# A change to a kernel

A Trainium2 kernel in raw Bass. Each change is traced through the code before it is run; then its result is given, and at the end why.

## The inputs

From the reference program:

~~~python
kernel_name = 'mk_seq_preln_d1_jaxref_r4_7a8758'
~~~

The reference program's inputs, by name, type and shape:

~~~text
L0_attn_x_bld: float32 [2, 2048, 256]
L0_attn_Wq: float32 [256, 16, 64]
L0_attn_Wkv_down: float32 [256, 64]
L0_attn_Wk_up: float32 [64, 16, 64]
L0_attn_Wv_up: float32 [64, 16, 64]
L0_attn_Wout: float32 [16, 64, 256]
L0_ffn_router_W: float32 [2, 256, 6]
L0_ffn_router_b: float32 [2, 6]
L0_ffn_gate_bias: float32 [2, 6]
L0_ffn_exp_Wup: float32 [6, 256, 256]
L0_ffn_exp_bup: float32 [6, 256]
L0_ffn_exp_Wg: float32 [6, 256, 256]
L0_ffn_exp_bg: float32 [6, 256]
L0_ffn_exp_Wdown: float32 [6, 256, 256]
L0_ffn_exp_bdown: float32 [6, 256]
L0_ffn_share_Wup: float32 [256, 512]
L0_ffn_share_bup: float32 [512]
L0_ffn_share_Wg: float32 [256, 256]
L0_ffn_share_bg: float32 [256]
L0_ffn_share_Wdown: float32 [256, 256]
L0_ffn_share_bdown: float32 [256]
L0_ffn_norm_w: float32 [2, 256]
~~~

## The kernel

This version passes the check below. Parts that the changes do not touch are left out, as marked.

~~~python
from contextlib import ExitStack
import numpy as np
import concourse.bass as bass
from concourse import mybir
F32 = mybir.dt.float32
F32R = mybir.dt.float32r
BF16 = mybir.dt.bfloat16
ALU = mybir.AluOpType
ACT = mybir.ActivationFunctionType
AX = mybir.AxisListType
P = 128
B, L, D = 2, 2048, 256
H, HD, LD = 16, 64, 64
# ... lines 14 to 17 left out
BLK = 512
TPB = BLK // P
QB = L // BLK
KT = L // P
PAIRS = H // 2
NBLK = B * QB
SCALE = float(HD) ** -0.5
MASK = -1.0e30
LN_EPS, RMS_EPS = 1e-5, 1e-6
DMA = 16
# ... lines 28 to 33 stand in the diff
def clear_semaphores(nc, sems):
    for s in sems:
        nc.sync.sem_clear(s)
    nc.all_engine_barrier()
def build_weights(nc, T, w):
    with ExitStack() as ctx:
        def sb(name, shape, dt=F32):
            return ctx.enter_context(nc.sbuf_tensor(name, shape, dt))
        names = ["loaded", "zeroed", "made", "m_ready", "n_ready", "hi_done", "consts", "lo_done"]
        S = {n: ctx.enter_context(nc.semaphore("w_" + n)) for n in names}
        wq = sb("wq", [HD, H, D])
        wk = sb("wk", [HD, H, LD])
        wv = sb("wv", [HD, H, LD])
        wo = sb("wo", [HD, H, D])
        wd = sb("wd", [P, DT, LD])
        mask_f = sb("mask_f", [P, 2, P])
        ps = T["ps"]
        with nc.Block() as block:
            @block.sync
            def _(sp):
                sp.dma_start(wq[:, :, :], w["wqT"].rearrange("h k d -> k h d")).then_inc(S["loaded"], DMA)
                sp.dma_start(wk[:, :, :], w["wkT"].rearrange("h k c -> k h c")).then_inc(S["loaded"], DMA)
                sp.dma_start(wv[:, :, :], w["wvT"].rearrange("h k c -> k h c")).then_inc(S["loaded"], DMA)
                sp.dma_start(wo[:, :, :], w["wout"].rearrange("h k d -> k h d")).then_inc(S["loaded"], DMA)
                sp.dma_start(wd[:, :, :], w["wdown"].rearrange("(t p) c -> p t c", p=P)).then_inc(S["loaded"], DMA)
            @block.gpsimd
            def _(pool):
                pool.memset(T["ident"][:, :], 0.0).then_inc(S["zeroed"], 1)
                pool.memset(mask_f[:, :, :], 0.0).then_inc(S["zeroed"], 1)
                pool.memset(T["minus_half"][:, :], -0.5).then_inc(S["zeroed"], 1)
                pool.wait_ge(S["zeroed"], 3)
                pool.affine_select(out=T["ident"][:, :], in_=T["ident"][:, :], compare_op=ALU.not_equal, fill=1.0,
# ... lines 66 to 70 left out
            def _(pe):
                pe.wait_ge(S["loaded"], 5 * DMA)
                for dt in range(DT):
                    for h in range(H):
                        mm = pe.matmul(ps[:, 2 * dt + h // 8, (h % 8) * LD:(h % 8 + 1) * LD],
                                       wq[:, h, dt * P:(dt + 1) * P], wk[:, h, :], start=True, stop=True)
                mm.then_inc(S["m_ready"], 1)
                for h in range(H):
                    half, pr = h % 2, h // 2
                    mm = pe.matmul(ps[half * LD:(half + 1) * LD, 4 + pr // 2, (pr % 2) * D:(pr % 2 + 1) * D],
# ... lines 81 to 83 left out
            def _(act):
                act.wait_ge(S["m_ready"], 1)
                for dt in range(DT):
                    for b2 in range(2):
                        act.activation(T["m_hi"][:, 4 * b2:4 * b2 + 4, dt, :], ps[:, 2 * dt + b2, :].rearrange(
                            "p (a c) -> p a c", c=P), ACT.Copy, scale=SCALE).then_inc(S["hi_done"], 1)
                act.wait_ge(S["n_ready"], 1)
                for b2 in range(4):
                    act.activation(T["n_hi"][:, 2 * b2:2 * b2 + 2, :], ps[:, 4 + b2, :].rearrange(
                        "p (a c) -> p a c", c=D), ACT.Copy).then_inc(S["hi_done"], 1)
                for half in range(2):
                    act.activation(T["wd_hi"][:, :, half * LD:(half + 1) * LD], wd[:, :, :],
                                   ACT.Copy).then_inc(S["hi_done"], 1)
            @block.vector
            def _(dve):
                dve.wait_ge(S["made"], 3)
                dve.tensor_copy(T["ident_r"][:, :], T["ident"][:, :]).then_inc(S["consts"], 1)
                dve.tensor_copy(T["mask_kq"][:, :], mask_f[:, 0, :]).then_inc(S["consts"], 1)
                dve.tensor_copy(T["mask_qk"][:, :], mask_f[:, 1, :]).then_inc(S["consts"], 1)
                n = 0
                for dt in range(DT):
                    for b2 in range(2):
                        n += 1
                        dve.wait_ge(S["hi_done"], n)
                        dve.scalar_tensor_tensor(
                            out=T["m_lo"][:, 4 * b2:4 * b2 + 4, dt, :],
                            in0=ps[:, 2 * dt + b2, :].rearrange("p (a c) -> p a c", c=P), scalar=SCALE,
                            in1=f32(T["m_hi"][:, 4 * b2:4 * b2 + 4, dt, :]),
                            op0=ALU.mult, op1=ALU.subtract).then_inc(S["lo_done"], 1)
                for b2 in range(4):
                    n += 1
                    dve.wait_ge(S["hi_done"], n)
                    dve.tensor_tensor(T["n_lo"][:, 2 * b2:2 * b2 + 2, :],
                                      ps[:, 4 + b2, :].rearrange("p (a c) -> p a c", c=D),
                                      f32(T["n_hi"][:, 2 * b2:2 * b2 + 2, :]), ALU.subtract).then_inc(S["lo_done"], 1)
                for half in range(2):
                    n += 1
                    dve.wait_ge(S["hi_done"], n)
                    dve.tensor_tensor(T["wd_lo"][:, :, half * LD:(half + 1) * LD], wd[:, :, :],
                                      f32(T["wd_hi"][:, :, half * LD:(half + 1) * LD]),
                                      ALU.subtract).then_inc(S["lo_done"], 1)
        clear_semaphores(nc, S.values())
def build_latents(nc, T, x_seq):
    with ExitStack() as ctx:
        def sb(name, shape, dt=F32):
            return ctx.enter_context(nc.sbuf_tensor(name, shape, dt))
        names = [f"loaded{g}" for g in range(QB)] + ["stats", "mean", "var", "rstd", "normed", "turned", "x_hi", "x_lo",
                 "lat", "k_hi", "lat_copied", "k_lo", "lat_turned", "v_hi", "v_lo", "filled"]
        S = {n: ctx.enter_context(nc.semaphore("l_" + n)) for n in names}
# ... lines 133 to 138 left out
        lat = sb("llat", [LD, L])
        ps, xh, xl, kh, kl, va, vc = (T[k] for k in ("ps", "xt_hi", "xt_lo", "k_hi", "k_lo", "v_hi", "v_lo"))
        x_v = x_seq.rearrange("(t p) d -> p t d", p=P)
        with nc.Block() as block:
            @block.sync
            def _(sp):
                for g in range(QB):
                    sp.dma_start(x[:, TPB * g:TPB * (g + 1), :],
                                 x_v[:, TPB * g:TPB * (g + 1), :]).then_inc(S[f"loaded{g}"], DMA)
            @block.gpsimd
            def _(pool):
                pool.memset(f32(kl[LD:LD + 1, :]), 1.0).then_inc(S["filled"], 1)
                pool.wait_ge(S["filled"], 1)
                pool.memset(f32(va[:, :, LD:P]), 1.0).then_inc(S["filled"], 1)
                pool.memset(f32(vc[:, :, LD:P]), 0.0).then_inc(S["filled"], 1)
                for g in range(QB):
# ... lines 155 to 158 left out
                    pool.tensor_tensor(rs[:, ts, :], ve[:, ts, :], T["minus_half"][:, 0:TPB, None],
                                       ALU.pow).then_inc(S["rstd"], 1)
            @block.vector
            def _(dve):
                def norm(g):
                    dve.wait_ge(S[f"loaded{g}"], DMA)
# ... lines 165 to 170 left out
                    for t in range(TPB * g, TPB * (g + 1)):
                        dve.tensor_scalar(xn[:, t, :], x[:, t, :], mv[:, t, 0:1], rs[:, t, :],
                                          ALU.subtract, ALU.mult).then_inc(S["normed"], 1)
                def split_x(g):
                    for dt in range(DT):
                        dve.wait_ge(S["x_hi"], DT * g + dt + 1)
                        o = (slice(None), dt, slice(BLK * g, BLK * (g + 1)))
                        dve.tensor_tensor(xl[o], ps[:, 2 * (g % 2) + dt, :], f32(xh[o]), ALU.subtract).then_inc(S["x_lo"], 1)
                def split_k(g):
                    c = slice(BLK * g, BLK * (g + 1))
                    dve.wait_ge(S["lat_copied"], g + 1)
                    dve.tensor_tensor(kl[0:LD, c], lat[:, c], f32(kh[0:LD, c]), ALU.subtract).then_inc(S["k_lo"], 1)
                def split_v(g):
                    dve.wait_ge(S["v_hi"], g + 1)
                    o = (slice(None), slice(TPB * g, TPB * (g + 1)), slice(0, LD))
                    dve.tensor_tensor(vc[o], ps[:, 6 + g % 2, 0:TPB * LD].rearrange("p (t c) -> p t c", c=LD),
                                      f32(va[o]), ALU.subtract).then_inc(S["v_lo"], 1)
                norm(0)
                for g in range(QB):
                    if g + 1 < QB:
# ... lines 191 to 195 left out
            def _(pe):
                def turn(g):
                    pe.wait_ge(S["normed"], TPB * (g + 1))
                    if g >= 2:
                        pe.wait_ge(S["x_lo"], DT * (g - 1))
                    for dt in range(DT):
                        for j in range(TPB):
                            mm = pe.transpose(ps[:, 2 * (g % 2) + dt, j * P:(j + 1) * P],
                                              xn[:, TPB * g + j, dt * P:(dt + 1) * P], T["ident"][:, :])
                    mm.then_inc(S["turned"], 1)
                def latents(g):
                    c = slice(BLK * g, BLK * (g + 1))
# ... lines 208 to 211 left out
                    for n, (a, m, dt) in enumerate(terms):
                        mm = pe.matmul(ps[:, 4 + g % 2, :], T[a][:, dt, :], m[:, dt, c],
                                       start=n == 0, stop=n == len(terms) - 1)
                    mm.then_inc(S["lat"], 1)
                def turn_latents(g):
# ... lines 217 to 219 left out
                    for j in range(TPB):
                        t = TPB * g + j
                        mm = pe.transpose(ps[:, 6 + g % 2, j * LD:(j + 1) * LD], lat[:, t * P:(t + 1) * P],
                                          T["ident"][0:LD, 0:LD])
                    mm.then_inc(S["lat_turned"], 1)
                turn(0)
                for g in range(QB):
                    if g + 1 < QB:
                        turn(g + 1)
# ... lines 229 to 231 left out
            def _(act):
                for g in range(QB):
                    c = slice(BLK * g, BLK * (g + 1))
                    act.wait_ge(S["turned"], g + 1)
                    for dt in range(DT):
                        act.activation(xh[:, dt, c], ps[:, 2 * (g % 2) + dt, :], ACT.Copy).then_inc(S["x_hi"], 1)
                    act.wait_ge(S["lat"], g + 1)
                    act.activation(kh[:, c], ps[:, 4 + g % 2, :], ACT.Copy).then_inc(S["k_hi"], 1)
                    act.activation(lat[:, c], ps[0:LD, 4 + g % 2, :], ACT.Copy).then_inc(S["lat_copied"], 1)
                    act.wait_ge(S["lat_turned"], g + 1)
                    act.activation(va[:, TPB * g:TPB * (g + 1), 0:LD],
                                   ps[:, 6 + g % 2, 0:TPB * LD].rearrange("p (t c) -> p t c", c=LD),
                                   ACT.Copy).then_inc(S["v_hi"], 1)
        clear_semaphores(nc, S.values())
BANK_JOBS = [(1, "row", 0, 3), (5, "row", 1, 0), (8, "proj", 2, 0), (13, "row", 1, 1), (16, "proj", 2, 1),
# ... lines 247 to 250 left out
FIRST_SPLITS = 7
ON_DVE = [s % 3 == 0 for s in range(2 * STEPS)]
DVE_LOS, POOL_LOS = sum(ON_DVE), 2 * STEPS - sum(ON_DVE)
def los_before(s, on_dve):
    return sum(1 for t in range(s) if ON_DVE[t] == on_dve)
def same_bank_before(s):
# ... lines 257 to 263 stand in the diff
        names = ["staged",
                 "max_scored",
                 "max_read",
                 "part_max",
                 "neg_max",
                 "bank_made",
                 "bank_read",
                 "q_hi", "q_lo", "q_copy",
                 "scored",
                 "probs",
# ... lines 274 to 282 stand in the diff
        stage_lo = sb("stage_lo", [P, DT, P], F32R)
        q_raw = sb("q_raw", [P, L])
        qa = [sb(f"q_parts{i}", [P, L], F32R) for i in range(2)]
        qc = [sb(f"q_row{i}", [LD + 1, L], F32R) for i in range(2)]
        pr = sb("pr", [P, 4, BLK])
        ph = sb("ph", [P, 4, BLK], F32R)
        pl = sb("pl", [P, 4, BLK], F32R)
# ... lines 290 to 297 stand in the diff
            kept = [j for j in BANK_JOBS if not (last and j[2] == 2)]
            return [(n, j) for n, j in enumerate(kept) if j[0] == s]
        def splits_at(s, last):
            kept = [j for j in SPLITS if not (last and j[1] >= 2)]
            return [(n, j) for n, j in enumerate(kept) if j[0] == s]
        def row_job(head, qb, last):
            kept = [j for j in BANK_JOBS if not (last and j[2] == 2)]
            at = [n for n, j in enumerate(kept) if j[1:] == ("row", head, qb)]
            if at:
                return at[0] + 1
            at = [n for n, j in enumerate(BANK_JOBS) if j[1:] == ("row", head + 2, qb)]
            return at[0] + 1 - len(BANK_JOBS)
        FIRST_JOBS = QB + FIRST_ROWS
        NJOBS, NSPLITS = len(BANK_JOBS), len(SPLITS)
        def turns(eng, turn):
            turn(0, True, False)
# ... lines 314 to 319 stand in the diff
            if head == 1:
                return (QB, None) if first else (FIRST_JOBS + NJOBS * (p - 1) + jobs[0] + 1, 2 * STEPS * p)
            return read, 2 * STEPS * p + STEPS * (head - 2) + block_end(qb) + 1
        def wait_lo(eng, p, s):
            if s < 0:
                p, s = p - 1, s + 2 * STEPS
# ... lines 326 to 329 left out
        def make_lo(eng, p, s, first, sem):
            qb, kt = SCORE_STEPS[s % STEPS]
            w = BLK - P * max(0, kt - TPB * qb)
            eng.wait_ge(S["probs_hi"], 2 * STEPS * p + s + 1)
            if not (first and s < 4):
                eng.wait_ge(S["latent_used"], 2 * STEPS * p + s - 3)
            eng.tensor_tensor(pl[:, s % 4, 0:w], pr[:, s % 4, 0:w], f32(ph[:, s % 4, 0:w]),
                              ALU.subtract).then_inc(sem, 1)
        with nc.Block() as block:
            @block.sync
            def _(sp):
                def stage(pair, projected):
                    if projected is not None:
# ... lines 343 to 366 stand in the diff
                    pe.wait_ge(S["staged"], 2 * DMA * (pair + 1))
                    pe.wait_ge(S["bank_read"], job)
                    c = slice(BLK * qb, BLK * (qb + 1))
                    terms = [(a, m, dt) for a, m in ((stage_hi, xh), (stage_hi, xl), (stage_lo, xh)) for dt in range(DT)]
                    for n, (a, m, dt) in enumerate(terms):
                        mm = pe.matmul(ps[:, BANK, :], a[:, dt, :], m[:, dt, c], start=n == 0, stop=n == len(terms) - 1)
                    mm.then_inc(S["bank_made"], 1)
                def row(qb, block_no, job):
                    pe.wait_ge(S["neg_max"], block_no + 1)
                    pe.wait_ge(S["bank_read"], job)
                    for j in range(TPB):
                        mm = pe.transpose(ps[0:LD + 1, BANK, j * P:(j + 1) * P], neg[:, qb % 2, j, :], T["ident"][:, :])
                    mm.then_inc(S["bank_made"], 1)
                def max_scores(half, m, split_no, n, first=False):
# ... lines 381 to 384 left out
                    if not first:
                        pe.wait_ge(S["max_read"], n - 1)
                    w = BLK if c < i // TPB else P * (i % TPB + 1)
                    diag = c == i // TPB
                    mm = pe.matmul(ps[:, MAX_BANK + m % 2, 0:w], qa[half][:, i * P:(i + 1) * P],
                                   kh[:, c * BLK:c * BLK + w], start=True, stop=not diag)
                    if diag:
                        mm = pe.matmul(ps[:, MAX_BANK + m % 2, w - P:w], T["ident_r"][:, :], T["mask_qk"][:, :],
                                       start=False, stop=True)
                    mm.then_inc(S["max_scored"], 1)
                def scores(half, m, s, p, first, last):
# ... lines 396 to 400 left out
                    if not (first and s < 3):
                        pe.wait_ge(S["probs_hi"], 2 * STEPS * p + same_bank_before(s) + 1)
                    out = ps[:, SCORE_BANK + s % 3, 0:BLK - off]
                    q = slice(BLK * qb + off, BLK * (qb + 1))
# ... lines 405 to 407 left out
                    mm = pe.matmul(out, kl[0:LD + 1, k], qc[half][:, q], start=False, stop=not diag)
                    if diag:
                        mm = pe.matmul(out[:, 0:P], T["ident_r"][:, :], T["mask_kq"][:, :], start=False, stop=True)
                    mm.then_inc(S["scored"], 1)
                def use_latents(p, s):
                    half, m = s // STEPS, s % STEPS
                    qb, kt = SCORE_STEPS[m]
                    off = P * max(0, kt - TPB * qb)
                    pe.wait_ge(S["probs_hi"], 2 * STEPS * p + s + 1)
                    if ON_DVE[s]:
                        pe.wait_ge(S["lo_dve"], DVE_LOS * p + los_before(s + 1, True))
                    else:
                        pe.wait_ge(S["lo_pool"], POOL_LOS * p + los_before(s + 1, False))
# ... lines 421 to 427 stand in the diff
                    pe.matmul(out, va[:, kt, :], ph[:, b, 0:w], start=kt == 0, stop=False)
                    pe.matmul(out, vc[:, kt, :], ph[:, b, 0:w], start=False, stop=False)
                    pe.matmul(out, va[:, kt, :], pl[:, b, 0:w], start=False,
                              stop=kt == TPB * (qb + 1) - 1).then_inc(S["latent_used"], 1)
                def turn(p, first, last):
                    for s in range(2 * STEPS):
                        half, m = s // STEPS, s % STEPS
                        if not (last and half == 1):
                            split_no = 8 * p + 4 * (half + 1) + MAX_STEPS[m][0] // TPB
                            max_scores(1 - half, m, split_no, STEPS + 2 * STEPS * p + s)
                        for n, (_, kind, head, qb) in jobs_at(s, last):
                            job = FIRST_JOBS + NJOBS * p + n
                            if kind == "row":
                                row(qb, 8 * p + 4 * head + qb, job)
                            else:
                                project(p + 1, qb, job)
                        scores(half, m, s, p, first, last)
                        if s >= LAG:
                            use_latents(p, s - LAG)
                        elif not first:
                            use_latents(p - 1, 2 * STEPS + s - LAG)
                for qb in range(QB):
                    project(0, qb, qb)
                for m in range(STEPS):
                    max_scores(0, m, MAX_STEPS[m][0] // TPB, m, first=m < 2)
                    for qb in range(FIRST_ROWS):
                        if m == block_end(qb) + 2:
                            row(qb, qb, QB + qb)
                turns(pe, turn)
                for s in range(2 * STEPS - LAG, 2 * STEPS):
                    use_latents(PAIRS - 1, s)
            @block.scalar
            def _(act):
                def read_queries(pair, qb, job, first=False):
                    act.wait_ge(S["bank_made"], job + 1)
                    if not first:
# ... lines 464 to 466 left out
                    act.activation(q_raw[:, BLK * qb:BLK * (qb + 1)], ps[:, BANK, :], ACT.Copy).then_inc(S["bank_read"], 1)
                def read_row(half, qb, job):
                    act.wait_ge(S["bank_made"], job + 1)
                    act.activation(qc[half][LD:LD + 1, BLK * qb:BLK * (qb + 1)], ps[LD:LD + 1, BANK, :],
                                   ACT.Copy).then_inc(S["bank_read"], 1)
                def copy_queries(half, qb, read, scored):
                    if read is not None:
                        act.wait_ge(S["bank_read"], read)
                    if scored is not None:
# ... lines 476 to 483 stand in the diff
                        src = ps[:, SCORE_BANK + s % 3, 0:w]
                        if not (first and s < 4):
                            wait_lo(act, p, s - 4)
                        act.activation(pr[:, s % 4, 0:w], src, ACT.Exp).then_inc(S["probs"], 1)
                        if not (first and s < 4):
                            act.wait_ge(S["latent_used"], 2 * STEPS * p + s - 3)
                        act.activation(ph[:, s % 4, 0:w], src, ACT.Exp).then_inc(S["probs_hi"], 1)
                        for n, (_, kind, head, jqb) in jobs_at(s, last):
                            job = FIRST_JOBS + NJOBS * p + n
                            if kind == "row":
                                read_row(head % 2, jqb, job)
                            else:
                                read_queries(p + 1, jqb, job)
                        for n, (_, head, jqb) in splits_at(s, last):
                            copy_queries(head % 2, jqb, *split_waits(p, head, jqb, first))
                for qb in range(QB):
                    read_queries(0, qb, qb, first=True)
                for n in range(FIRST_SPLITS):
                    copy_queries(n // QB, n % QB, n % QB + 1, None)
# ... lines 503 to 508 stand in the diff
                    if los is not None:
                        pool.wait_ge(S["lo_pool"], los)
                    c = slice(BLK * qb, BLK * (qb + 1))
                    hi, lo = slice(half * LD, (half + 1) * LD), slice((1 - half) * LD, (2 - half) * LD)
                    pool.wait_ge(S["q_hi"], no + 1)
                    pool.tensor_tensor(qa[half][lo, c], q_raw[hi, c], f32(qa[half][hi, c]),
                                       ALU.subtract).then_inc(S["q_lo"], 1)
                    pool.wait_ge(S["q_lo"], no + 1)
                def turn(p, first, last):
                    for s in range(2 * STEPS):
                        if not ON_DVE[s]:
                            make_lo(pool, p, s, first, S["lo_pool"])
                        for n, (_, head, qb) in splits_at(s, last):
                            split_lo(head % 2, qb, FIRST_SPLITS + NSPLITS * p + n,
                                     POOL_LOS * p + los_before(s + 1, False))
                for n in range(FIRST_SPLITS):
                    split_lo(n // QB, n % QB, n)
                turns(pool, turn)
            @block.vector
            def _(dve):
                def split_hi(half, qb, read, scored):
                    dve.wait_ge(S["bank_read"], read)
                    if scored is not None:
                        dve.wait_ge(S["scored"], scored)
# ... lines 533 to 551 stand in the diff
                        if not (last and half == 1):
                            qb = MAX_STEPS[m][0] // TPB
                            h2, q2 = (half + 1, qb - 2) if qb >= 2 else (half, qb + 2)
                            kept = [j for j in BANK_JOBS if not (last and j[2] == 2)]
                            at = [k for k, j in enumerate(kept) if j[1:] == ("row", h2, q2)]
                            if at:
                                made = FIRST_JOBS + NJOBS * p + at[0] + 1
                            else:
                                made = FIRST_JOBS + NJOBS * p + row_job(h2, q2, last)
                            read_max(m, STEPS + 2 * STEPS * p + s, 8 * p + 4 * (half + 1) + qb, made)
                        for n, (_, head, qb) in splits_at(s, last):
# ... lines 563 to 574 stand in the diff
                    src = ps[:, MAX_BANK + m % 2, :]
                    dst = part[:, qb % 2, j, c:c + 1]
                    dve.wait_ge(S["max_scored"], n + 1)
                    w = BLK if c < qb else P * (j + 1)
                    ins = dve.tensor_reduce(dst, src[:, 0:w], AX.X, ALU.max)
                    ins.then_inc(S["max_read"], 1)
                    if j == TPB - 1 and c == qb:
# ... lines 582 to 587 left out
                        dve.tensor_scalar(neg[:, qb % 2, :, LD], mx[:, qb % 2, :], -1.0, None,
                                          ALU.mult).then_inc(S["neg_max"], 1)
                dve.memset(neg[:, :, :, :], 0.0).then_inc(S["zeroed"], 1)
                dve.wait_ge(S["zeroed"], 1)
                for n in range(FIRST_SPLITS):
                    split_hi(n // QB, n % QB, n % QB + 1, None)
                for m in range(STEPS):
# ... lines 595 to 601 stand in the diff
        return ctx.enter_context(nc.sbuf_tensor(name, shape, dt))
    return {
        "ps": ctx.enter_context(nc.psum_tensor("ps", [P, 8, BLK], F32)),
        "ident": sb("ident", [P, P]), "minus_half": sb("minus_half", [P, TPB]),
        "n_hi": sb("n_hi", [P, PAIRS, D], F32R), "n_lo": sb("n_lo", [P, PAIRS, D], F32R),
    }
def attention_tensors(nc, ctx):
    def sb(name, shape, dt=F32):
        return ctx.enter_context(nc.sbuf_tensor(name, shape, dt))
    return {
        "ident_r": sb("ident_r", [P, P], F32R),
        "mask_kq": sb("mask_kq", [P, P], F32R), "mask_qk": sb("mask_qk", [P, P], F32R),
        "m_hi": sb("m_hi", [P, PAIRS, DT, P], F32R), "m_lo": sb("m_lo", [P, PAIRS, DT, P], F32R),
        "wd_hi": sb("wd_hi", [P, DT, P], F32R), "wd_lo": sb("wd_lo", [P, DT, P], F32R),
        "xt_hi": sb("xt_hi", [P, DT, L], F32R), "xt_lo": sb("xt_lo", [P, DT, L], F32R),
        "k_hi": sb("k_hi", [P, L], F32R), "k_lo": sb("k_lo", [LD + 1, L], F32R),
        "v_hi": sb("v_hi", [P, KT, P], F32R), "v_lo": sb("v_lo", [P, KT, P], F32R),
    }
def build_mixture_weights(nc, W, w):
    with ExitStack() as ctx:
        def sb(name, shape, dt=F32):
            return ctx.enter_context(nc.sbuf_tensor(name, shape, dt))
        S = {n: ctx.enter_context(nc.semaphore("mw_" + n)) for n in ("up_in", "gate_in", "down_in", "small_in", "hi", "lo", "filled")}
# ... lines 625 to 630 left out
        total = {"small_in": DMA * (len(small) + ROUNDS), "up_in": DMA * (E + 2), "gate_in": DMA * (E + 1), "down_in": DMA * (E + 1)}
        with nc.Block() as block:
            @block.sync
            def _(sp):
                for k in small:
                    dst = W[k]
                    sp.dma_start(dst[tuple(slice(None) for _ in dst.shape)], w[k]).then_inc(S["small_in"], DMA)
                for c in range(ROUNDS):
                    sp.dma_start(raw["router"][:, c, :, :],
                                 w["router_w"][c].rearrange("(t p) e -> p t e", p=P)).then_inc(S["small_in"], DMA)
                for k, s, src, shared in (("up", "up_in", "exp_up", "share_up"), ("gate", "gate_in", "exp_gate", "share_gate"),
                                          ("down", "down_in", "exp_down", "share_down")):
                    for e in range(E):
                        sp.dma_start(raw[k][:, e, :, :], w[src][e].rearrange("(t p) i -> p t i", p=P)).then_inc(S[s], DMA)
                    for e in range(2 if k == "up" else 1):
                        sp.dma_start(raw[k][:, E + e, :, :],
                                     w[shared][:, e * I:(e + 1) * I].rearrange("(t p) i -> p t i", p=P)).then_inc(S[s], DMA)
            @block.scalar
            def _(act):
                for k, s, es in units:
                    act.wait_ge(S[s], total[s])
                    act.activation(W[k + "_hi"][:, es, :, :], raw[k][:, es, :, :], ACT.Copy).then_inc(S["hi"], 1)
# ... lines 653 to 665 left out
def build_tokens(nc, W, F, y_next, x_next, out_block, t, inputs):
    with ExitStack() as ctx:
        names = ["y_hi", "y_lo", "proj", "x1", "stats", "mean", "var", "rstd", "x_norm", "turned", "xt_hi", "xt_lo",
                 "up", "h", "h_hi", "h_lo", "gate", "silu", "g", "g_hi", "g_lo", "down", "sum",
                 "routed", "route", "diff", "tanh", "weights", "w_turned", "w_copied", "bias", "seeded",
                 "squares", "scale_var", "scale", "scaled", "out_ready", "stored", "ones"]
        S = {n: ctx.enter_context(nc.semaphore(f"f{inputs['tag']}_" + n)) for n in names}
        y_in, x_in = inputs["y_in"], inputs["x_in"]
        ps, ident = W["ps"], W["ident"]
# ... lines 675 to 681 left out
        with nc.Block() as block:
            @block.sync
            def _(sp):
                if y_next is not None:
                    sp.wait_ge(S["y_lo"], PAIRS)
                    sp.dma_start(y_raw[:, :, :], y_next).then_inc(y_in, DMA)
                    sp.wait_ge(S["x1"], 2)
                    sp.dma_start(x_raw[:, :, :], x_next).then_inc(x_in, DMA)
                for j in range(TPB):
                    sp.wait_ge(S["out_ready"], j + 1)
                    sp.dma_start(out_block[:, j, :], xf[:, j, :]).then_inc(S["stored"], DMA)
                sp.wait_ge(S["stored"], DMA * TPB)
            @block.tensor
            def _(pe):
# ... lines 696 to 763 left out
                for pair in range(PAIRS):
                    pe.wait_ge(S["y_hi"], pair + 1)
                    pe.wait_ge(S["y_lo"], pair + 1)
                    for j in range(TPB):
                        for n, (a, b) in enumerate(((y_hi, "hi"), (y_hi, "lo"), (y_lo, "hi"))):
                            mm = pe.matmul(ps[:, DOWN + j // 2, (j % 2) * D:(j % 2 + 1) * D], a[:, pair, j * P:(j + 1) * P],
                                           W["n_" + b][:, pair, :], start=pair == 0 and n == 0 and j % 2 == 0,
                                           stop=pair == PAIRS - 1 and n == 2, skip_group_check=True)
                        if pair == PAIRS - 1 and j % 2:
# ... lines 773 to 789 left out
            def _(act):
# ... lines 791 to 807 left out
                act.wait_ge(y_in, DMA * (t + 1))
                for pair in range(PAIRS):
                    act.activation(y_hi[:, pair, :], y_raw[:, pair, :], ACT.Copy).then_inc(S["y_hi"], 1)
                for c in range(ROUNDS):
                    act.wait_ge(S["turned"], c + 1)
                    for dt in range(DT):
                        act.activation(xth[:, dt, :], ps[:, AUX + dt, :], ACT.Copy).then_inc(S["xt_hi"], 1)
                    for e in range(NE + 1):
# ... lines 816 to 822 left out
                        if e == 1:
                            act.wait_ge(S["w_turned"], c + 1)
                            act.activation(F["weights_t"][:, :], ps[0:NE, AUX + 1, :], ACT.Copy).then_inc(S["w_copied"], 1)
            @block.gpsimd
            def _(pool):
                def rsqrt(dst, var, src, a, b, ready, n, var_done, done):
                    pool.wait_ge(ready, n)
                    pool.tensor_scalar(var, src, a, b, ALU.mult, ALU.add).then_inc(var_done, 1)
                for pair in range(1, PAIRS, 2):
# ... lines 832 to 838 left out
                for c in range(ROUNDS):
# ... lines 840 to 852 left out
                    for j in range(TPB):
                        n = TPB * c + j
                        pool.wait_ge(S["squares"], n + 1)
                        pool.tensor_scalar(F["var"][:, j, :], F["ss"][:, j, :], 1.0 / D, RMS_EPS, ALU.mult,
# ... lines 857 to 860 left out
            def _(dve):
# ... lines 862 to 866 left out
                def choose(c):
# ... lines 868 to 871 left out
                    route_step(dve.tensor_tensor(g[:, :, :], src, W["router_b"][:, c, None, :].broadcast_to([P, TPB, E]), ALU.add))
                    route_step(dve.tensor_tensor(b[:, :, :], g[:, :, :], W["gate_bias"][:, c, None, :].broadcast_to([P, TPB, E]), ALU.add))
                    other = b[:, :, None, :].broadcast_to([P, TPB, E, E])
                    own = b[:, :, :, None].broadcast_to([P, TPB, E, E])
                    route_step(dve.tensor_tensor(pair[:, :, :, :], other, own, ALU.is_gt))
                    route_step(dve.tensor_tensor(eq[:, :, :, :], other, own, ALU.is_equal))
                    route_step(dve.tensor_tensor(eq[:, :, :, :], eq[:, :, :, :], W["earlier"][:, :, :, :], ALU.mult))
# ... lines 879 to 881 left out
                    route_step(dve.tensor_tensor(b[:, :, :], F["chosen"][:, :, :], g[:, :, :], ALU.mult))
                    route_step(dve.tensor_reduce(F["both"][:, :], b[:, :, :], AX.X, ALU.add))
                    route_step(dve.tensor_tensor(b[:, :, :], g[:, :, :], F["both"][:, :, None].broadcast_to([P, TPB, E]), ALU.subtract))
                    dve.tensor_tensor(F["diff"][:, :, :], b[:, :, :], g[:, :, :], ALU.add).then_inc(S["diff"], 1)
                def weigh(c):
                    dve.wait_ge(S["tanh"], c + 1)
                    route_step(dve.tensor_scalar(F["tanh"][:, :, :], F["tanh"][:, :, :], 0.5, 0.5, ALU.mult, ALU.add))
                    dve.tensor_tensor(F["weights"][:, :, 0:E], F["tanh"][:, :, :], F["chosen"][:, :, :],
                                      ALU.mult).then_inc(S["weights"], 1)
# ... lines 891 to 897 left out
                def gated(c, e):
                    q = NE * c + e
                    for m in range(2):
                        dve.wait_ge(S["silu"], 2 * q + m + 1)
                        dve.tensor_tensor(s_[:, q % 2, m, :], s_[:, q % 2, m, :], h[:, q % 2, m, :], ALU.mult).then_inc(S["g"], 1)
# ... lines 903 to 907 left out
                def add_expert(c, e):
                    q = NE * c + e
                    for j in range(TPB):
# ... lines 911 to 915 left out
                        dve.scalar_tensor_tensor(out=acc[:, j, :], in0=ps[:, DOWN + j // 2, (j % 2) * D:(j % 2 + 1) * D],
                                                 scalar=F["weights"][:, j, e:e + 1], in1=acc[:, j, :],
                                                 op0=ALU.mult, op1=ALU.add).then_inc(S["sum"], 1)
                dve.memset(F["weights"][:, :, E:NE], 1.0).then_inc(S["ones"], 1)
                for pair in range(0, PAIRS, 2):
# ... lines 921 to 923 left out
                dve.wait_ge(x_in, DMA * (t + 1))
# ... lines 925 to 936 left out
                for j in range(TPB):
                    dve.tensor_scalar(xf[:, j, :], x1[:, j, :], F["mv"][:, j, 0:1], F["rs"][:, j, :],
                                      ALU.subtract, ALU.mult).then_inc(S["x_norm"], 1)
                for c in range(ROUNDS):
# ... lines 941 to 960 left out
                    for j in range(TPB):
# ... lines 962 to 965 left out
                        dve.tensor_tensor_reduce(F["junk"][:, :], acc[:, j, :], acc[:, j, :], 1.0, 0.0, ALU.mult, ALU.add,
                                                 F["ss"][:, j, :]).then_inc(S["squares"], 1)
                    for j in range(TPB):
                        n = TPB * c + j
                        dve.wait_ge(S["scale"], n + 1)
                        dve.scalar_tensor_tensor(out=xf[:, j, :], in0=acc[:, j, :], scalar=F["rs"][:, j, :],
                                                 in1=W["norm_w"][:, c, :], op0=ALU.mult, op1=ALU.mult).then_inc(S["scaled"], 1)
# ... lines 973 to 976 left out
def build_mixture(nc, W, w, y_dram, out):
    with ExitStack() as ctx:
        def sb(name, shape, dt=F32):
            return ctx.enter_context(nc.sbuf_tensor(name, shape, dt))
# ... lines 981 to 992 left out
        F = {"y_raw": sb("y_raw", [P, PAIRS, BLK]), "x_raw": sb("x_raw", [P, TPB, D]), "x1": sb("x1", [P, TPB, D]),
             "xf": sb("xf", [P, TPB, D]), "acc": sb("acc", [P, TPB, D]),
             "parts": sb("parts", [P, 2, 4, 2, BLK], F32R), "h": sb("h", [P, 2, 2, BLK]), "s": sb("s", [P, 2, 2, BLK]),
             "xt_hi": sb("xft_hi", [P, DT, BLK], F32R), "xt_lo": sb("xft_lo", [P, DT, BLK], F32R),
# ... lines 997 to 1001 left out
             "weights": sb("weights", [P, TPB, NE]), "weights_t": sb("weights_t", [NE, BLK])}
# ... lines 1003 to 1005 left out
        out_v = out.rearrange("b (q j p) d -> (b q) p j d", p=P, j=TPB)
        y_v = y_dram.rearrange("b q p h n -> (b q) p h n")
        nc.sync.dma_start(F["y_raw"][:, :, :], y_v[0]).then_inc(y_in, DMA)
        nc.sync.dma_start(F["x_raw"][:, :, :], x_v[0]).then_inc(x_in, DMA)
        with nc.Fori(0, NBLK - 1) as t:
            build_tokens(nc, W, F, y_v[t + 1], x_v[t + 1], out_v[t], t, {"y_in": y_in, "x_in": x_in, "tag": "a"})
# ... lines 1012 to 1017 stand in the diff
            A = dict(T) | attention_tensors(nc, attention)
            build_weights(nc, A, w)
# ... lines 1020 to 1026 stand in the diff
           L0_ffn_router_W, L0_ffn_router_b, L0_ffn_gate_bias, L0_ffn_exp_Wup, L0_ffn_exp_bup, L0_ffn_exp_Wg,
           L0_ffn_exp_bg, L0_ffn_exp_Wdown, L0_ffn_exp_bdown, L0_ffn_share_Wup, L0_ffn_share_bup, L0_ffn_share_Wg,
           L0_ffn_share_bg, L0_ffn_share_Wdown, L0_ffn_share_bdown, L0_ffn_norm_w):
    import concourse.bacc as bacc
    from concourse.bass_utils import run_bass_kernel_spmd as run
    def per_partition(*biases):
        rows = np.concatenate([np.asarray(b).reshape(-1, 2, P) for b in biases])
        return rows.transpose(2, 0, 1).reshape(P, -1)
    def every_partition(a):
        return np.broadcast_to(np.asarray(a)[None], (P, *np.asarray(a).shape))
# ... lines 1037 to 1050 left out
    w = {n: nc.dram_tensor("in_" + n, v.shape, mybir.dt.from_np(v.dtype), kind="ExternalInput").ap() for n, v in arrays.items()}
    out = nc.dram_tensor("out", (B, L, D), F32, kind="ExternalOutput").ap()
# ... lines 1053 to 1055 left out
~~~

## The check

Each version is built for the chip and then run in the instruction-level simulator with its race detector on. The run must end, and the outputs must be finite and agree with the reference within bounds. A version can fail by a data race, a semaphore race, a deadlock, NaN or inf, wrong values, a read of memory that it has not written, or a refusal by the build. The simulator fills memory that was never written with NaN and refuses most reads of bytes that still belong to an earlier tile.

## Change 1, to the kernel above

~~~diff
--- before.py
+++ after.py
@@ -28,6 +28,8 @@
 SCORE_STEPS = [(qb, kt) for qb in range(QB) for kt in range(TPB * (qb + 1))]
 MAX_STEPS = [(TPB * qb + j, c) for qb in range(QB) for j in range(TPB) for c in range(qb + 1)]
 STEPS = len(SCORE_STEPS)
+INVERT_AFTER = 8
+DIVIDE_AFTER = 13
 LAG = 3
 def f32(ap):
     return ap.bitcast(F32)
@@ -257,7 +259,7 @@
     return s - 3 if s >= 3 else max(t for t in range(2 * STEPS) if t % 3 == s) - 2 * STEPS
 def block_end(qb):
     return 2 * (qb + 1) * (qb + 2) - 1
-def build_attention(nc, T, y_seq):
+def build_attention(nc, T, y_seq, recip_rows):
     with ExitStack() as ctx:
         def sb(name, shape, dt=F32):
             return ctx.enter_context(nc.sbuf_tensor(name, shape, dt))
@@ -274,9 +276,13 @@
                  "probs_hi",
                  "lo_dve", "lo_pool",
                  "latent_used",
+                 "y_copied",
+                 "sums_in",
                  "recip",
+                 "recip_out",
+                 "recip_in",
                  "normed",
-                 "stored0", "stored1",
+                 "stored0", "stored1", "stored2", "stored3",
                  "zeroed"]
         S = {n: ctx.enter_context(nc.semaphore("a_" + n)) for n in names}
         stage_hi = sb("stage_hi", [P, DT, P], F32R)
@@ -290,8 +296,9 @@
         part = sb("part", [P, 2, TPB, QB])
         mx = sb("mx", [P, 2, TPB])
         neg = sb("neg", [P, 2, TPB, LD + 1])
-        rec = sb("rec", [LD, 2, BLK])
-        y = sb("y_norm", [P, 2, BLK])
+        y = sb("y_sums", [P, QB, BLK])
+        sums = sb("sums", [P, QB, TPB])
+        rec = sb("rec", [LD, QB, BLK])
         ps, xh, xl, kh, kl, va, vc = (T[k] for k in ("ps", "xt_hi", "xt_lo", "k_hi", "k_lo", "v_hi", "v_lo"))
         SCORE_BANK, MAX_BANK, Y_BANK, BANK = 0, 3, 5, 7
         def jobs_at(s, last):
@@ -314,6 +321,19 @@
             with eng.Fori(1, PAIRS - 1) as p:
                 turn(p, False, False)
             turn(PAIRS - 1, False, True)
+        def block_jobs(job, s, after, p, first):
+            for half in range(2):
+                for qb in range(QB):
+                    at = STEPS * half + block_end(qb) + after
+                    if at == s:
+                        job(p, half, qb)
+                    elif at == s + 2 * STEPS and not first:
+                        job(p - 1, half, qb)
+        def late_jobs(job, after):
+            for half in range(2):
+                for qb in range(QB):
+                    if STEPS * half + block_end(qb) + after >= 2 * STEPS:
+                        job(PAIRS - 1, half, qb)
         def split_waits(p, head, qb, first):
             jobs = [n for n, j in enumerate(BANK_JOBS) if j[1:] == ("proj", 2, qb)]
             read = FIRST_JOBS + NJOBS * p + jobs[0] + 1
@@ -343,24 +363,38 @@
                         sp.wait_ge(S["bank_made"], projected)
                     sp.dma_start(f32(stage_hi[:, :, :]), f32(T["m_hi"][:, pair, :, :])).then_inc(S["staged"], DMA)
                     sp.dma_start(f32(stage_lo[:, :, :]), f32(T["m_lo"][:, pair, :, :])).then_inc(S["staged"], DMA)
+                def divide(p, half, qb):
+                    n = 8 * p + 4 * half + qb
+                    sp.wait_ge(S["y_copied"], n + 1)
+                    sp.dma_start(sums[:, qb, :], y[LD:LD + 1, qb, :]).then_inc(S["sums_in"], DMA)
+                    sp.wait_ge(S["recip"], n + 1)
+                    sp.dma_start(recip_rows[qb], sums[:, qb, :]).then_inc(S["recip_out"], DMA)
+                    sp.wait_ge(S["recip_out"], DMA * (n + 1))
+                    sp.dma_start(rec[:, qb, :], recip_rows[qb:qb + 1, :, :].rearrange("a p j -> a (p j)").broadcast_to(
+                        [LD, BLK])).then_inc(S["recip_in"], DMA)
                 def store(p, half, qb):
                     sp.wait_ge(S["normed"], 8 * p + 4 * half + qb + 1)
-                    sp.dma_start(y_seq[qb, half * LD:(half + 1) * LD, p, :],
-                                 y[half * LD:(half + 1) * LD, qb % 2, :]).then_inc(S[f"stored{qb % 2}"], DMA)
-                def turn(p, more):
+                    sp.dma_start(y_seq[qb, half * LD:(half + 1) * LD, p, :], y[0:LD, qb, :]).then_inc(S[f"stored{qb}"], DMA)
+                def turn(p, more, first=False):
                     for half in range(2):
                         for qb in range(QB):
-                            store(p, half, qb)
+                            divide(p, half, qb)
+                            if half or qb:
+                                store(p, half - (qb == 0), (qb - 1) % QB)
+                            elif not first:
+                                store(p - 1, 1, QB - 1)
                             if more and (half, qb) == (0, 2):
                                 stage(p + 2, FIRST_JOBS + NJOBS * p + 8)
                 stage(0, None)
                 stage(1, QB)
-                with sp.Fori(0, PAIRS - 2) as p:
+                turn(0, True, first=True)
+                with sp.Fori(1, PAIRS - 2) as p:
                     turn(p, True)
                 with sp.Fori(PAIRS - 2, PAIRS) as p:
                     turn(p, False)
-                for parity in range(2):
-                    sp.wait_ge(S[f"stored{parity}"], DMA * H * QB // 2)
+                store(PAIRS - 1, 1, QB - 1)
+                for qb in range(QB):
+                    sp.wait_ge(S[f"stored{qb}"], DMA * H)
             @block.tensor
             def _(pe):
                 def project(pair, qb, job):
@@ -421,7 +455,7 @@
                     if kt == 0:
                         n = 4 * half + qb
                         if not isinstance(p, int) or 8 * p + n >= 2:
-                            pe.wait_ge(S["normed"], 8 * p + n - 1)
+                            pe.wait_ge(S["y_copied"], 8 * p + n - 1)
                     out = ps[:, Y_BANK + qb % 2, off:BLK]
                     b = s % 4
                     w = BLK - off
@@ -476,8 +510,14 @@
                         act.wait_ge(S["scored"], scored)
                     c = slice(BLK * qb, BLK * (qb + 1))
                     act.activation(qc[half][0:LD, c], q_raw[half * LD:(half + 1) * LD, c], ACT.Copy).then_inc(S["q_copy"], 1)
+                def copy_sums(p, half, qb):
+                    act.wait_ge(S["latent_used"], 2 * STEPS * p + STEPS * half + block_end(qb) + 1)
+                    if not isinstance(p, int) or 2 * p + half >= 1:
+                        act.wait_ge(S[f"stored{qb}"], DMA * (2 * p + half))
+                    act.activation(y[:, qb, :], ps[:, Y_BANK + qb % 2, :], ACT.Copy).then_inc(S["y_copied"], 1)
                 def turn(p, first, last):
                     for s in range(2 * STEPS):
+                        block_jobs(copy_sums, s, LAG + 1, p, first)
                         qb, kt = SCORE_STEPS[s % STEPS]
                         w = BLK - P * max(0, kt - TPB * qb)
                         act.wait_ge(S["scored"], 2 * STEPS * p + s + 1)
@@ -503,6 +543,7 @@
                 for qb in range(FIRST_ROWS):
                     read_row(0, qb, QB + qb)
                 turns(act, turn)
+                late_jobs(copy_sums, LAG + 1)
             @block.gpsimd
             def _(pool):
                 def split_lo(half, qb, no, los=None):
@@ -533,19 +574,12 @@
                     c = slice(BLK * qb, BLK * (qb + 1))
                     hi = slice(half * LD, (half + 1) * LD)
                     dve.tensor_copy(qa[half][hi, c], q_raw[hi, c]).then_inc(S["q_hi"], 1)
-                def finish(p, half, qb):
-                    n = 4 * half + qb
-                    s = STEPS * half + block_end(qb)
-                    dve.wait_ge(S["latent_used"], 2 * STEPS * p + s + 1)
-                    bank = Y_BANK + qb % 2
-                    dve.reciprocal(rec[:, qb % 2, :], ps[LD:P, bank, :]).then_inc(S["recip"], 1)
-                    dve.wait_ge(S["recip"], 8 * p + n + 1)
-                    if not isinstance(p, int) or 8 * p + n >= 2:
-                        dve.wait_ge(S[f"stored{qb % 2}"], DMA * (4 * p + n // 2))
-                    dve.tensor_tensor(y[half * LD:(half + 1) * LD, qb % 2, :], ps[0:LD, bank, :],
-                                      rec[:, qb % 2, :], ALU.mult).then_inc(S["normed"], 1)
-                finish_at = {(STEPS * half + block_end(qb) + LAG + 1) % (2 * STEPS): (half, qb)
-                             for half in range(2) for qb in range(QB)}
+                def invert(p, half, qb):
+                    dve.wait_ge(S["sums_in"], DMA * (8 * p + 4 * half + qb + 1))
+                    dve.reciprocal(sums[:, qb, :], sums[:, qb, :]).then_inc(S["recip"], 1)
+                def divide(p, half, qb):
+                    dve.wait_ge(S["recip_in"], DMA * (8 * p + 4 * half + qb + 1))
+                    dve.tensor_tensor(y[0:LD, qb, :], y[0:LD, qb, :], rec[:, qb, :], ALU.mult).then_inc(S["normed"], 1)
                 def turn(p, first, last):
                     for s in range(2 * STEPS):
                         half, m = s // STEPS, s % STEPS
@@ -563,12 +597,8 @@
                             split_hi(head % 2, qb, *split_waits(p, head, qb, first))
                         if ON_DVE[s]:
                             make_lo(dve, p, s, first, S["lo_dve"])
-                        if s in finish_at:
-                            fh, fq = finish_at[s]
-                            if STEPS * fh + block_end(fq) + LAG + 1 < 2 * STEPS:
-                                finish(p, fh, fq)
-                            elif not first:
-                                finish(p - 1, fh, fq)
+                        block_jobs(invert, s, INVERT_AFTER, p, first)
+                        block_jobs(divide, s, DIVIDE_AFTER, p, first)
                 def read_max(m, n, block_no, made):
                     i, c = MAX_STEPS[m]
                     j, qb = i % TPB, i // TPB
@@ -595,7 +625,8 @@
                     qb = MAX_STEPS[m][0] // TPB
                     read_max(m, m, qb, QB + qb - 1 if qb >= 2 else None)
                 turns(dve, turn)
-                finish(PAIRS - 1, 1, QB - 1)
+                late_jobs(invert, INVERT_AFTER)
+                late_jobs(divide, DIVIDE_AFTER)
         clear_semaphores(nc, S.values())
 def shared_tensors(nc, ctx):
     def sb(name, shape, dt=F32):
@@ -1012,6 +1043,7 @@
         build_tokens(nc, W, F, None, None, out_v[NBLK - 1], NBLK - 1, {"y_in": y_in, "x_in": x_in, "tag": "b"})
 def build(nc, w, out):
     y_dram = nc.dram_tensor("y_latent", [B, QB, P, PAIRS, BLK], F32).ap()
+    recip_rows = nc.dram_tensor("recip_rows", [QB, P, TPB], F32).ap()
     with ExitStack() as ctx:
         T = shared_tensors(nc, ctx)
         with ExitStack() as attention:
@@ -1020,7 +1052,7 @@
             with nc.Fori(0, B) as b:
                 build_latents(nc, A, w["x"][b])
                 nc.disable_value_cache = True
-                build_attention(nc, A, y_dram[b])
+                build_attention(nc, A, y_dram[b], recip_rows)
                 nc.disable_value_cache = False
         build_mixture(nc, T, w, y_dram, out)
 def kernel(L0_attn_x_bld, L0_attn_Wq, L0_attn_Wkv_down, L0_attn_Wk_up, L0_attn_Wv_up, L0_attn_Wout,
~~~

### Trace

1. Hunks in order.
 - Constants `INVERT_AFTER = 8`, `DIVIDE_AFTER = 13`.
 - `build_attention` gains `recip_rows`, a DRAM tensor [4, 128, 4].
 - New semaphores: `y_copied`, `sums_in`, `recip_out`, `recip_in`, `stored2`, `stored3`.
 - `y` becomes [128, 4, 512]; `sums` [128, 4, 4] is new; `rec` becomes [64, 4, 512].
 - `block_jobs` and `late_jobs` place per-block work.
 - Sync: new `divide`, `store` from `y[0:LD, qb, :]`, new turn order, peeled pair 0, new final waits.
 - Tensor: the Y bank is guarded by `y_copied` instead of `normed`.
 - Scalar: `copy_sums` copies banks 5 and 6 to `y`.
 - Vector: `finish` and its waits on `latent_used`, `recip`, `stored` go; `invert` and `divide` come.
 - `build` allocates and passes `recip_rows`.

2. Space. `y` grows from 4 to 8 KiB per partition, `rec` likewise, `sums` is 64 bytes. The tensors printed live in attention are about 100 KiB (`n_*` 16, `m_*` 16, `wd_*` 2, `xt_*` 32, `k_*` 16, `v_*` 16, small 2) plus about 84 KiB here. That is about 185 KiB, against 208 KiB usable on the Trainium skill's SBUF page. It fits.

3. Block positions. `block_end` gives 3, 11, 23, 39, and STEPS is 40. With n = 8p + 4*half + qb, the ends are 3, 11, 23, 39, 43, 51, 63, 79, then 83. The gaps are 8, 12, 16, 4, 8, 12, 16, 4. Copy falls at end+4, invert at end+8, divide at end+13. Only n = 7 mod 8 crosses the turn: copy at s=3, invert at s=7, divide at s=12 of the next turn, with `p - 1`. `late_jobs` picks only (1, 3) for each kind: 83, 87 and 92 reach 80, while 63+13=76 does not. Every job runs once.

4. Are the Y banks safe? `copy_sums` waits `latent_used` at the block's last count. PE enters block n under `y_copied` >= n-1, which covers copies 0 to n-2, the last user of the same bank. For n=4, PE uses step 40 during step 43 and needs copy 2, at step 27. For n=5 it does so at step 47 and needs copy 3, at step 43. Reads of the bank by the Vector engine are gone, so the moved wait covers its only reader.

5. Are bytes of `y` reused early? The copy for (half, qb) waits `stored{qb}` >= 16*(2p+half), all earlier stores of that slot. The store follows `normed`, which follows `recip_in`, hence `recip_out`, `recip` and `sums_in`. So the DMA read of row 64 and the multiply on rows 0 to 63 are both finished. Each `stored{qb}` has one store in flight, because the next needs the next copy. The final wait 16*16 matches 2 halves times 8 pairs. This closes.

6. Are the values right? `va[:, :, LD:P]` is 1 and `vc` there is 0, so row 64 is the sum. The row goes to [128, 4] as element 4p+j, returns to `recip_rows[qb]` as [p, j], and `a p j -> a (p j)` restores column order. The first DMA pairs [1, 512] with [128, 4], equal in count but not in shape; whether the builder accepts that is not settled by the printed lines. Rows 0:64 times `rec` then go to the correct half of `y_seq`.

7. Can the queues block each other? Sync runs divide(n), store(n-1), divide(n+1). Before divide(n) it needs `normed` of n-2, at end(n-2)+13, ahead of invert n since two gaps total at least 12. `stage` sits after divide (0,2), whose `recip_in` is already issued, so the Vector divide at step 36 is not held by the `bank_made` wait. For copy n=6 at step 67, store 2 follows sync's divide 3, whose invert is at step 47. No cycle appears. `turn(p)` in the loops uses `p - 1` from p=1 on, and the last store is issued after them.

8. `sums_in` and `recip_out`: can two DMAs share a count? `sums_in` of n+1 is issued only after `recip` >= n+1, which itself follows the wait on `sums_in` n. `recip_out` n is waited on before `recip_in` n is issued. One DMA is in flight on each.

9. `recip_in`: can two be in flight? Sync issues `recip_in` n, then store(n-1), which waits only on `normed` n (jobs through n-1). Then come `sums_in` n+1, `recip` n+2, `recip_out` n+1 and `recip_in` n+1. None waits on `recip_in` n; store(n), which would, comes after divide(n+1). Only the Vector engine can order them, by reaching divide n before invert n+1.

10. With gap 8, end(n)+13 precedes end(n)+16, so the order holds; with 12 and 16 also. With gap 4, for n=3: end 39, divide at s=52; next block end 43, invert at s=51. Invert 4 runs one step before divide 3. Thus `recip` reaches 5, and sync may issue `recip_in` 4 while the Vector engine has not yet waited for `recip_in` >= 64. The same holds for n=7 and 8: s=11 runs invert 8, s=12 runs divide 7.

11. Does anything else prove `recip_in` 3 finished? `copy_sums` 4 waits `stored0` of n=0 and `latent_used`; `recip_out` 4 counts its own semaphore. Both `recip_in` DMAs are on the sync queue, but the Trainium skill's DMA page says completion is not FIFO per issuing engine, and that two in-flight DMAs sharing one semaphore can satisfy a wait early. From 48, the value 64 can be made from parts of DMAs 3 and 4. The multiply reading `rec[:, 3, :]` then lacks an order after its DMA.

12. Reuse of `rec` and `recip_rows`: slot n+4 is written after sync has waited `normed` of n. This closes, as does `sums`, through the `recip_out` wait.

13. Weighing: the addressing, banks and slots close. The `recip_in` count at each half boundary stays open by step 10, and exists on every run as a missing order, even though DMA 3 usually ends long before. The likely first failure is that wait being met by different increments; a data race on `rec` is its consequence. The shape mismatch in step 6 is a smaller doubt.

Verdict before the run: it fails with a semaphore race (chance of passing: 27 in 100).

### Result

The version passed the check.

## Why change 1 passed

A near version deadlocked:

~~~text
DeadlockException: Deadlock detected!
simulate(): machine quiescent with 19 timeline(s) still parked — deadlock:
  core 0 I-15930: parked on SemWait { wait: SyncWait { sync_type: semaphore, id: 149, ant_name: Some("a_normed"), wait_mode: sem_ge_reg, wait_value: None, wait_reg: Some("SP_tmp_703") }, receive_overhead_ns: 0 }
  core 0 I-1991: parked on SemWait { wait: SyncWait { sync_type: semaphore, id: 130, ant_name: Some("a_max_read"), wait_mode: sem_ge_imm, wait_value: Some(93), wait_reg: None }, receive_overhead_ns: 29 }
[cut]
~~~

From that version to this one:

~~~diff
--- before.py
+++ after.py
@@ -376,17 +376,22 @@
                     sp.wait_ge(S["normed"], 8 * p + 4 * half + qb + 1)
                     sp.dma_start(y_seq[qb, half * LD:(half + 1) * LD, p, :], y[0:LD, qb, :]).then_inc(S[f"stored{qb}"], DMA)
-                def turn(p, more):
+                def turn(p, more, first=False):
                     for half in range(2):
                         for qb in range(QB):
                             divide(p, half, qb)
-                            store(p, half, qb)
+                            if half or qb:
+                                store(p, half - (qb == 0), (qb - 1) % QB)
+                            elif not first:
+                                store(p - 1, 1, QB - 1)
                             if more and (half, qb) == (0, 2):
                                 stage(p + 2, FIRST_JOBS + NJOBS * p + 8)
                 stage(0, None)
                 stage(1, QB)
-                with sp.Fori(0, PAIRS - 2) as p:
+                turn(0, True, first=True)
+                with sp.Fori(1, PAIRS - 2) as p:
                     turn(p, True)
                 with sp.Fori(PAIRS - 2, PAIRS) as p:
                     turn(p, False)
+                store(PAIRS - 1, 1, QB - 1)
                 for qb in range(QB):
                     sp.wait_ge(S[f"stored{qb}"], DMA * H)
~~~

The tightest place is the half boundary, where consecutive block ends (39 and 43) are only 4 steps apart. Vector then runs `invert` of block 4 at s=51, before `divide` of block 3 at s=52.

In the near version sync called `store(p, half, qb)` straight after `divide` of the same block. It waited for `normed` of block 3 before issuing `sums_in` of block 4, which Vector needed at s=51: a cycle. The message fits. `a_normed` is parked on `SP_tmp_703`. `a_max_read` waits for 93, which is `n - 1` for n = 40 + 54. Vector stopped in s=51 leaves only 92 reads. The message prints no Vector entry, so that link is inferred from the code.

The passing version stores one block late: `store(p, half - (qb == 0), (qb - 1) % QB)`. Before block 4 it needs only block 2's `normed`, from s=36. Any two gaps total at least 12, so this holds throughout. Peeling pair 0 and the final `store(PAIRS - 1, 1, QB - 1)` keep the delayed stores complete.

The shared `recip_in` count holds too. The Trainium skill's DMA page says a semaphore increment lands only after every earlier write from that engine, across queues. The full `recip_out` wait, likely on all 16 engines, therefore puts `recip_in` 3 before `recip_in` 4 is issued. No chip run shows it.

The trace in hindsight. Step 11 went wrong: "`recip_out` 4 counts its own semaphore". It assumed that a separate semaphore proves nothing about an earlier DMA. `recip_out` 4 is issued on the sync queue after `recip_in` 3. Its [128, 4] patterns should spread over 16 engines, and `sp.wait_ge(S["recip_out"], DMA * (n + 1))` demands the full count before `recip_in` 4 is issued. By the DMA page's strongly ordered increment, each engine's earlier writes have then landed. The page's non-FIFO warning, which the step cited, concerns a later DMA on fewer engines, so it does not apply here.

Step 9's "Only the Vector engine can order them" missed the same wait; that none waits on `recip_in` n itself is true. Step 10 is right, but the missing order that steps 11 and 13 conclude from it is false. Step 6's shape doubt was settled by the build accepting the transfer. Step 7 found the relation that prevents the near version's cycle, and its counts stand.

To carry over. When two DMAs share a count, check whether a full wait on a later DMA on the same queue, spread over all 16 engines, falls between them. When a queue issues a block's loads and then waits on its result, compare that with the order in which the consuming engine visits neighbouring blocks.
